# Expert phase: part of the down projection of each shared group moved into the next group's up projection, with the row loads and stores reordered to match

A Trainium2 kernel in raw Bass, reviewed for correctness before it was run.

## The reference

~~~python
import numpy as np
import jax
import jax.numpy as jnp
def _softmax(x, axis=-1):
    return jax.nn.softmax(x, axis=axis)
def _gelu(x):
    return jax.nn.gelu(x, approximate=True)
def _silu(x):
    return jax.nn.silu(x)
def _sigmoid(x):
    return jax.nn.sigmoid(x)
def _layernorm(x, axis=-1, eps=1e-05):
    m = jnp.mean(x, axis=axis, keepdims=True)
    v = jnp.var(x, axis=axis, keepdims=True)
    return (x - m) / jnp.sqrt(v + eps)
def _scatter_add(tgt, idx, src, axis=0):
    return tgt.at[idx].add(src)
def _segment_sum(src, seg, n):
    return jax.ops.segment_sum(src, seg, n)
kernel_name = 'mk_flamingo_gated_d1_seqx_r2_573eb0'
def setup_inputs(seed: int=0):
    np.random.seed(seed)
    _w = jnp.asarray
    def _rec_inputs():
        import jax
        import jax.numpy as jnp
        _rk = jax.random.key(seed)
        x = 0.0003765 + 1 * jax.random.normal(jax.random.fold_in(_rk, 1), (16, 512, 1024), jnp.float32)
        _lenS = 512 - jax.random.randint(jax.random.fold_in(_rk, 7), (16,), 0, max(1, 512 // 4) + 1, jnp.int32)
        _lenS2 = 512 - jax.random.randint(jax.random.fold_in(_rk, 8), (16,), 0, max(1, 512 // 4) + 1, jnp.int32)
        _ctx_2048P = jax.random.normal(jax.random.fold_in(_rk, 11), (16, 16, 1024), jnp.float32)
        _ctx_2048c = jax.random.dirichlet(jax.random.fold_in(_rk, 511), 0.3 * jnp.ones((16,), jnp.float32), (16, 512))
        _ctx_2048t = jnp.einsum('bsk,bkd->bsd', _ctx_2048c, _ctx_2048P)
        _ctx_2048t = _ctx_2048t * jax.lax.rsqrt(jnp.mean(jnp.square(_ctx_2048t)) + 1e-12) * 0.953939
        ctx_2048 = -0.000292821 + 1.00034 * (_ctx_2048t + 0.3 * jax.random.normal(jax.random.fold_in(_rk, 611), (16, 512, 1024), jnp.float32))
        _g = jax.random.normal(jax.random.fold_in(_rk, 9001), (2, 1), jnp.float32)
        _g = jnp.sign(_g) * jnp.maximum(jnp.abs(_g), 1.0) + (_g == 0) * 1.0
        g_xattn = _g[0]
        g_ffn = _g[1]
        return (x, ctx_2048, g_xattn, g_ffn)
    x, ctx_2048, g_xattn, g_ffn = _rec_inputs()
    def _L0_xattn_setup():
        import jax, jax.numpy as jnp
        import numpy as np
        key = jax.random.key(seed)
        k1, k2, k3, k4, k5 = jax.random.split(key, 5)
        B, D_MODEL, L = (2, 512, 1024)
        HEAD_DIM = 8
        H = D_MODEL // HEAD_DIM
        return {'k': jax.random.normal(k1, (B, D_MODEL, L), dtype=jnp.float32), 'v': jax.random.normal(k2, (B, D_MODEL, L), dtype=jnp.float32), 'q': jax.random.normal(k3, (B, D_MODEL, L), dtype=jnp.float32), 'ssm_kernel': jax.random.normal(k4, (H, L), dtype=jnp.float32), 'D': jax.random.normal(k5, (H,), dtype=jnp.float32), 'head_dim': HEAD_DIM}
    _L0_xattn_all = _L0_xattn_setup()
    _L0_xattn_in = {k: v for k, v in _L0_xattn_all.items() if k in ('ssm_kernel', 'D')}
    del _L0_xattn_all
    def _L0_ffn_setup():
        import jax, jax.numpy as jnp
        import numpy as np
        TOP_K = 2
        CAPACITY_FACTOR = 1.0
        def _ffn(x, w1, w2):
            h = x @ w1
            x1, x2 = jnp.split(h, 2, axis=-1)
            return x1 * jax.nn.silu(x2) @ w2
        key = jax.random.key(seed)
        ks = jax.random.split(key, 6)
        B, S, D, F, E_r, E_s = (4, 1024, 1024, 512, 7, 1)
        sc_in = 1.0 / np.sqrt(D)
        sc_mid = 1.0 / np.sqrt(F)
        return {'x': jax.random.normal(ks[0], (B, S, D), dtype=jnp.float32), 'gate_w': jax.random.normal(ks[1], (D, E_r), dtype=jnp.float32) * sc_in, 'expert_bias': jnp.zeros((E_r,), dtype=jnp.float32), 'shared_w1': jax.random.normal(ks[2], (E_s, D, 2 * F), dtype=jnp.float32) * sc_in, 'shared_w2': jax.random.normal(ks[3], (E_s, F, D), dtype=jnp.float32) * sc_mid, 'routed_w1': jax.random.normal(ks[4], (E_r, D, 2 * F), dtype=jnp.float32) * sc_in, 'routed_w2': jax.random.normal(ks[5], (E_r, F, D), dtype=jnp.float32) * sc_mid}
    _L0_ffn_all = _L0_ffn_setup()
    _L0_ffn_in = {k: v for k, v in _L0_ffn_all.items() if k in ('gate_w', 'expert_bias', 'shared_w1', 'shared_w2', 'routed_w1', 'routed_w2')}
    del _L0_ffn_all
    return {'x': x, 'ctx_2048': ctx_2048, 'g_xattn': g_xattn, 'g_ffn': g_ffn, 'L0_xattn_ssm_kernel': _L0_xattn_in['ssm_kernel'], 'L0_xattn_D': _L0_xattn_in['D'], 'L0_ffn_gate_w': _L0_ffn_in['gate_w'], 'L0_ffn_expert_bias': _L0_ffn_in['expert_bias'], 'L0_ffn_shared_w1': _L0_ffn_in['shared_w1'], 'L0_ffn_shared_w2': _L0_ffn_in['shared_w2'], 'L0_ffn_routed_w1': _L0_ffn_in['routed_w1'], 'L0_ffn_routed_w2': _L0_ffn_in['routed_w2']}
def reference(x, ctx_2048, g_xattn, g_ffn, L0_xattn_ssm_kernel, L0_xattn_D, L0_ffn_gate_w, L0_ffn_expert_bias, L0_ffn_shared_w1, L0_ffn_shared_w2, L0_ffn_routed_w1, L0_ffn_routed_w2):
    import jax
    import jax.numpy as jnp
    def _L0_xattn_ref(k, v, q, ssm_kernel, D, head_dim):
        import jax, jax.numpy as jnp
        import numpy as np
        B, HD, L = k.shape
        H = HD // head_dim
        fft_size = 2 * L
        k_ = k.reshape(B, H, head_dim, L)
        v_ = v.reshape(B, H, head_dim, L)
        q_ = q.reshape(B, H, head_dim, L)
        kv = jnp.einsum('bhil,bhjl->bijhl', k_, v_)
        kv_f = jnp.fft.rfft(kv, n=fft_size)
        kernel_f = jnp.fft.rfft(ssm_kernel, n=fft_size)
        y = jnp.fft.irfft(kv_f * kernel_f, n=fft_size)[..., :L]
        out = y + kv * D[None, None, None, :, None]
        out = jnp.einsum('bijhl,bhil->bjhl', out, q_)
        out = jnp.transpose(out, (0, 2, 1, 3)).reshape(B, H * head_dim, L)
        return out.astype(k.dtype)
    def _L0_ffn_ref(x, gate_w, expert_bias, shared_w1, shared_w2, routed_w1, routed_w2):
        import jax, jax.numpy as jnp
        import numpy as np
        TOP_K = 2
        CAPACITY_FACTOR = 1.0
        def _ffn(x, w1, w2):
            h = x @ w1
            x1, x2 = jnp.split(h, 2, axis=-1)
            return x1 * jax.nn.silu(x2) @ w2
        B, S, D = x.shape
        E_r = gate_w.shape[1]
        T = B * S
        capacity = max(1, int(CAPACITY_FACTOR * T / E_r))
        flat_x = x.reshape(T, D)
        shared_sum = jax.vmap(_ffn, in_axes=(None, 0, 0))(flat_x, shared_w1, shared_w2).sum(0)
        gate_logits = flat_x @ gate_w + expert_bias
        aff = jax.nn.sigmoid(gate_logits)
        _, topk_idx = jax.lax.top_k(aff, TOP_K)
        mask = (topk_idx[:, :, None] == jnp.arange(E_r)[None, None, :]).any(axis=1)
        score = jnp.where(mask, aff, -1.0).T
        _, sel_idx = jax.lax.top_k(score, capacity)
        kept = jnp.take_along_axis(mask.T, sel_idx, axis=1)
        w = jnp.where(kept, jnp.take_along_axis(aff.T, sel_idx, axis=1), 0.0)
        inp = flat_x[sel_idx]
        out = jax.vmap(_ffn)(inp, routed_w1, routed_w2)
        routed_sum = jnp.zeros_like(flat_x).at[sel_idx].add(out * w[:, :, None])
        return (shared_sum + routed_sum).reshape(B, S, D)
    x = x + jnp.tanh(g_xattn[0]) * _L0_xattn_ref(ctx_2048, ctx_2048, _layernorm(x, axis=-1), L0_xattn_ssm_kernel, L0_xattn_D, 8)
    x = x + jnp.tanh(g_ffn[0]) * _L0_ffn_ref(_layernorm(x, axis=-1), L0_ffn_gate_w, L0_ffn_expert_bias, L0_ffn_shared_w1, L0_ffn_shared_w2, L0_ffn_routed_w1, L0_ffn_routed_w2)
    return x
_drawn_inputs = setup_inputs
def setup_inputs(seed=0):
    import zlib
    import numpy as np
    out = dict(_drawn_inputs(seed))
    spreads = {'L0_ffn_expert_bias': (0.0, 0.8)}
    factors = {'L0_ffn_gate_w': 7.734,
     'L0_ffn_shared_w1': 5.918,
     'L0_ffn_shared_w2': 5.914,
     'L0_ffn_routed_w1': 7.207,
     'L0_ffn_routed_w2': 7.21}
    for name, (base, spread) in spreads.items():
        noise = np.random.default_rng([zlib.crc32(name.encode()), seed]).standard_normal(out[name].shape)
        drawn = base * np.exp(spread * noise) if base else spread * noise
        out[name] = jnp.asarray(drawn.astype(out[name].dtype))
    for name, factor in factors.items():
        out[name] = (out[name] * factor).astype(out[name].dtype)
    return out
~~~

## The kernel before

This version passed the check below.

Parts that the change does not touch are left out, as marked.

~~~python
import math
import numpy as np
import concourse.bass as bass
from concourse import mybir
from collections import namedtuple
from contextlib import ExitStack
F32 = mybir.dt.float32
F32R = mybir.dt.float32r
I32 = mybir.dt.int32
ALU = mybir.AluOpType
ACT = mybir.ActivationFunctionType
AX = mybir.AxisListType
P = 128
BANK = 512
HD = 8
PAIRS = HD * (HD + 1) // 2
EPS = 1e-5
LN = slice(0, 2)
PAD = 1152
class Pool:
    def __init__(self, nc, ctx, tag):
        self.nc, self.ctx, self.tag = nc, ctx, tag
    def sb(self, name, shape, dt=F32):
        return self.ctx.enter_context(self.nc.sbuf_tensor(f"{self.tag}_{name}", shape, dt))
    def ps(self, name, shape, dt=F32):
        return self.ctx.enter_context(self.nc.psum_tensor(f"{self.tag}_{name}", shape, dt))
    def sem(self, name):
        return self.ctx.enter_context(self.nc.semaphore(f"{self.tag}_{name}"))
# ... lines 29 to 33 left out
def prepare_filters(nc, ssm_kernel, D, filt_hi, filt_lo, z_d, out):
    H, L = ssm_kernel.shape
    T = z_d.shape[0] - P
# ... lines 37 to 68 left out
def gated_conv(nc, x, xT, cT, g_xattn, gate_w, expert_bias, filt_hi, filt_lo, z_d, zT_d, logit_d, out):
    B, S, L = x.shape
    H = S // HD
    NT = L // P
    G = NT // 2
    E = gate_w.shape[1]
    NB = B // 2
    D1 = HD // 2 - 1
    RUN = HD * (D1 + 1)
    QX = HD + D1
    M = G * B
    HALF = L // 2
    assert B * HD == P and H % 2 == 0 and H >= 6 and HD == 8 and RUN + HD // 2 == PAIRS and HALF == BANK
    x_rows = x.rearrange("b (h j) l -> h b j l", j=HD)
    z_rows = z_d[0:B * S, :].rearrange("(b h j) l -> h b j l", b=B, j=HD)
    o_rows = out[0:B * S, :].rearrange("(b h j) l -> h b j l", b=B, j=HD)
    def toeplitz(filt):
        return bass.AP(filt.tensor, 0, [[PAD, H], [1, P], [1, L]])
    t_hi, t_lo = toeplitz(filt_hi), toeplitz(filt_lo)
    with ExitStack() as ctx:
# ... lines 89 to 144 left out
        ROOT = 3
        block = ctx.enter_context(nc.Block())
        def keys_of(half):
            return slice((1 - half) * G, (2 - half) * G)
        def runs(t, half, offset, *dims):
            a = t[:, half * G:(half + 1) * G]
            return bass.AP(a.tensor, a.offset + offset, [a.ap[0], [QX, M], *dims])
        def wait(eng, sem, value):
            if not (isinstance(value, int) and value <= 0):
                eng.wait_ge(sem, value)
        def steady(eng, step):
# ... lines 156 to 163 left out
        def uses(n, u):
            return 8 * (n - u) + 16
        @block.sync
        def _(sp):
# ... lines 168 to 193 left out
            def step(h, u, ahead, back, back2):
                if ahead:
                    load_filter(h + 1, 1 - u)
                if not (isinstance(h, int) and h >= H - 2):
                    load_keys(h + 2)
                if back2:
# ... lines 200 to 218 left out
        def _(pool):
# ... lines 220 to 223 left out
            def roots(k, h):
# ... lines 225 to 227 left out
                pool.wait_ge(told[k], 3 * h + 3)
                wait(pool, xhat_set if k == 0 else z_set, h)
                link(nc.gpsimd.tensor_tensor(root[k][:, 0:1], mv[k][:, 1:2], eps[:, :], ALU.add), 1)
                link(nc.gpsimd.tensor_tensor(root[k][:, 0:1], root[k][:, 0:1], minus_half[:, :], ALU.pow), 2)
# ... lines 232 to 340 left out
        def _(dve):
# ... lines 342 to 360 left out
            def multiply(h, u, half):
# ... lines 362 to 368 left out
                def place(first, *dims):
                    return bass.AP(base.tensor, base.offset + first, [base.ap[0], [HD * HD, M], *dims])
                nc.vector.tensor_tensor(place(0, [HD, D1 + 1], [1, HD]), near,
                                        runs(qx[u], half, 0, [1, D1 + 1], [1, HD]), ALU.mult)
# ... lines 373 to 378 left out
            def add_up(h, half):
# ... lines 380 to 386 left out
                nc.vector.tensor_tensor(oT[half][:, :, :].rearrange("p t (b j) -> p (t b) j", j=HD),
                                        prod[:, :, 0:HD], prod[:, :, HD:2 * HD], ALU.add).then_inc(added, 1)
            def residual(h, u, half):
                cols = slice(half * HALF, (half + 1) * HALF)
                dve.wait_ge(o_turned, 2 * h + half + 1)
# ... lines 392 to 421 left out
            def step(h, u, ahead, back, back2):
                if back:
                    residual(h - 1, 1 - u, 0)
                    multiply(h - 1, 1 - u, 1)
                if ahead:
# ... lines 427 to 434 left out
                if back:
                    residual(h - 1, 1 - u, 1)
                multiply(h, u, 0)
                add_up(h, 0)
# ... lines 439 to 441 left out
            steady(dve, step)
            residual(H - 1, 1, 0)
            multiply(H - 1, 1, 1)
            add_up(H - 1, 1)
            logits(H - 2)
            residual(H - 1, 1, 1)
            logits(H - 1)
        @block.tensor
        def _(pe):
# ... lines 451 to 522 left out
            gates(H - 1)
Grp = namedtuple("Grp", "kind k tile at nt u n i")
def experts(nc, zT_d, z_d, logit_d, list_d, g_ffn, shared_w1, shared_w2, routed_w1, routed_w2, out,
            capacity, slots, H):
    D, F2 = shared_w1.shape[1:]
    F = F2 // 2
    E = routed_w1.shape[0]
    C, FC = D // P, F // P
    PARTS = (4, 3, 3)
    PER = sum(PARTS)
    NG = len(PARTS)
    M = slots // PER
    TILES = E * PER
    GT = 4
    GS = H // GT
    HALF = D // 2
    B = P // HD
    T = B * H * HD
    S = H * HD
    BITS = 30
    assert slots == PER * M and M <= P and HALF <= BANK and H % (2 * GT) == 0 and GT * P <= BANK
    assert PER % 2 == 0 and E % 2 == 1 and E >= 5 and E * H <= BANK
    o_rows = out[0:T, :].rearrange("(b h j) l -> h b j l", b=B, j=HD)
    list_of = [list_d, nc.dram_tensor("list_e", (E * slots + P, 2), I32).ap()]
    def rows_of(n):
        return list_of[n][0:E * slots, :].rearrange("(r q) c -> q r c", q=M)
    with ExitStack() as ctx:
        m = Pool(nc, ctx, "moe")
# ... lines 551 to 557 left out
        zin = [m.sb(f"zin{t}", [P, D]) for t in range(2)]
        zh = m.sb("zh", [P, C, GT * P], F32R)
        zl = m.sb("zl", [P, C, GT * P], F32R)
        act_s = m.sb("act_s", [P, GT * P])
        hid = m.sb("hid", [P, GT * P])
        hh = [m.sb(f"hh{u}", [P, FC, GT * P], F32R) for u in range(2)]
        hl = [m.sb(f"hl{u}", [P, FC, GT * P], F32R) for u in range(2)]
        y = [m.sb(f"y{t}", [P, D]) for t in range(2)]
        ident = m.sb("ident", [P, P])
# ... lines 567 to 596 left out
        def carve(area):
            at = [0]
            def piece(*shape):
# ... lines 600 to 602 left out
                flat = area[:, at[0] - n:at[0]]
                return flat if len(shape) == 1 else flat.rearrange("p (a b) -> p a b", a=shape[0])
            return piece
        early = [carve(a) for a in (y[0], y[1])]
        logit, beat, itok, iexp = early[0](H, E), early[0](E, H), early[0](H), early[0](E)
        rank, row, col, rb, cb = early[1](E, H), *(early[1](P) for _ in range(4))
        itok, iexp = itok.bitcast(I32), iexp.bitcast(I32)
        pay_flat = pay[:, :, :, :].rearrange("p h n c -> p (h n c)")
# ... lines 611 to 661 left out
        def wait(eng, sem, value):
            if not (isinstance(value, int) and value <= 0):
                eng.wait_ge(sem, value)
        BIG = float(1 << 22)
        SCORE_STEPS = 13 + 3 * (E - 1)
        BIT_STEPS = 6
        STEPS = list(range(BITS)) + ["compare", "scan ties", "scan ties on", "keep", "scan kept", "scan kept on",
                                     "number", "first", "second", "weigh", "no second", "no first"]
        EACH = 2 * (FC - 1)
        PLACES = [["scores"]] + [STEPS[a:a + EACH] for a in range(0, len(STEPS), EACH)] + [[]]
        LEAD = len(PLACES)
        assert LEAD == 9 and GS >= LEAD + 3 and (GS - 1 - LEAD) % 2 == 0
        def shared(k):
            return Grp("shared", k, GT * k, 0, GT, k % 2 if isinstance(k, int) else None, 0, k if isinstance(k, int) else 2)
        def routed_group(n, k0, u0, i):
            at = sum(PARTS[:i])
            return Grp("routed", k0 + i, PER * (n - 1) + (H + at), at, PARTS[i], (u0 + i) % 2, n, i)
        def expert_groups(n, u0):
            return [routed_group(n, NG * (n - 1) + GS, u0, i) for i in range(NG)]
        def schedule(eng, group):
            def row(groups, before, behind):
                chain = [before, *groups, behind]
                for a in range(1, len(chain) - 1):
                    group(chain[a - 1], chain[a], chain[a + 1])
            def pair(k):
                return [shared(k)._replace(u=1), shared(k + 1)._replace(u=0)]
            lead = [shared(k) for k in range(LEAD)]
            row(lead, None, shared(LEAD))
            with eng.Fori(LEAD // 2, GS // 2 - 1) as p:
                row(pair(2 * p + 1), shared(2 * p)._replace(u=0), shared(2 * p + 3)._replace(u=1))
            firsts = expert_groups(1, 0)
            row([shared(GS - 1), *firsts], shared(GS - 2), expert_groups(2, 1)[0])
            with eng.Fori(0, (E - 3) // 2) as q:
                both = expert_groups(2 * q + 2, 1) + expert_groups(2 * q + 3, 0)
                row(both, expert_groups(2 * q + 1, 0)[-1], expert_groups(2 * q + 4, 1)[0])
            ends = expert_groups(E - 1, 1) + expert_groups(E, 0)
            row(ends, expert_groups(E - 2, 0)[-1], None)
        def width(grp):
            return P if grp.kind == "shared" else M
        def turnover(cur, nxt):
            return nxt is not None and nxt.kind == "routed" and nxt.i == 0
        def slot_at(grp, t):
            return (grp.at + t) % 2
        def round_at(grp, t):
            if grp.kind == "shared":
                return GT // 2 * grp.k + t // 2
            return PER // 2 * (grp.n - 1) + (grp.at + t) // 2
        def window(prev, nxt):
            halves = [("half", t, b) for t in range(prev.nt) for b in range(2)] if prev else []
            tiles = nxt.nt if nxt else 0
            order = []
            for a in range(max(len(halves), 1)):
                order += [("tile", t, None) for t in range(tiles) if t * max(len(halves), 1) // tiles == a]
                order += halves[a:a + 1]
            return order
        def block_cols(j, b):
            return slice(b * F + j * P, b * F + (j + 1) * P)
        @block.sync
        def _(sp):
            def load_pair(n, j, src):
                if j < 2:
                    wait(sp, w2h_set, FC * n)
                    wait(sp, w2l_set, FC * n)
                else:
                    sp.wait_ge(w1h_set, 2 * FC * n + 2 * (j - 1))
                    sp.wait_ge(w1l_set, 2 * FC * n + 2 * (j - 1))
                for b in range(2):
                    sp.dma_start(raw1[j % 2][:, :, b, :],
                                 src[:, block_cols(j, b)].rearrange("(c p) f -> p c f", p=P)).then_inc(w1_in[j], 16)
            def load_w2(n, src):
                sp.wait_ge(w1h_set, 2 * FC * (n + 1))
                sp.wait_ge(w1l_set, 2 * FC * (n + 1))
                sp.dma_start(raw2, src.rearrange("(c p) n -> p c n", p=P)).then_inc(w2_in, 16)
            def load_z(k, t):
                wait(sp, zh_set, GT * k + (t - 1))
                wait(sp, zl_set, GT * k + (t - 1))
                sp.dma_start(zin[t % 2][:, :], zT_d[GT * k + t].rearrange("p c n -> p (c n)")).then_inc(z_in[t % 2], 16)
            def residual(k, t):
                wait(sp, stored[t % 2], 16 * (GT // 2 * k + t // 2))
                sp.dma_start(y[t % 2][:, :], o_rows[GT * k + t]).then_inc(res_in[t % 2], 16)
            def store(k, t):
                sp.wait_ge(y_set, 2 * (GT * k + t) + 2)
                sp.dma_start(o_rows[GT * k + t], y[t % 2][:, :]).then_inc(stored[t % 2], 16)
            load_z(0, 0)
            load_pair(0, 0, shared_w1[0])
            load_z(0, 1)
            sp.dma_start(logit, logit_d).then_inc(logit_in, 16)
            sp.dma_start(g[:, :], g_ffn.rearrange("(a e) -> a e", a=1).to_broadcast([P, 1])).then_inc(const, 16)
            load_pair(0, 1, shared_w1[0])
            load_z(0, 2)
            load_z(0, 3)
            load_pair(0, 2, shared_w1[0])
            load_pair(0, 3, shared_w1[0])
            load_z(1, 0)
            load_z(1, 1)
            sp.wait_ge(list_made, 4)
            for n in range(2):
                sp.dma_start(rows_of(n), lists[0][:, :, :].bitcast(I32)).then_inc(list_init, 16)
            load_w2(0, shared_w2[0])
            sp.wait_ge(rdone, SCORE_STEPS)
            residual(0, 0)
            residual(0, 1)
            load_z(1, 2)
            load_z(1, 3)
            load_z(2, 0)
            load_z(2, 1)
            def shared_rows(k):
                load_z(k + 1, 2)
                load_z(k + 1, 3)
                store(k - 1, 0)
                residual(k - 1, 2)
                store(k - 1, 1)
                residual(k - 1, 3)
                load_z(k + 2, 0)
                load_z(k + 2, 1)
                store(k - 1, 2)
                residual(k, 0)
                store(k - 1, 3)
                residual(k, 1)
            with sp.Fori(1, LEAD) as k:
                shared_rows(k)
            sp.wait_ge(routed, 1)
            load_pair(1, 0, routed_w1[0])
            load_pair(1, 1, routed_w1[0])
            with sp.Fori(LEAD, GS - 2) as k:
                shared_rows(k)
            load_z(GS - 1, 2)
            load_z(GS - 1, 3)
            for t in range(4):
                store(GS - 3, t)
                if t < 2:
                    residual(GS - 3, t + 2)
                else:
                    residual(GS - 2, t - 2)
            for t in range(4):
                store(GS - 2, t)
                if t < 2:
                    residual(GS - 2, t + 2)
                    load_pair(1, t + 2, routed_w1[0])
                else:
                    residual(GS - 1, t - 2)
            load_w2(1, routed_w2[0])
            for t in range(4):
                store(GS - 1, t)
                if t < 2:
                    residual(GS - 1, t + 2)
            for t in range(2):
                sp.wait_ge(stored[t], 16 * (GT // 2 * GS))
                sp.sem_inc(y_free[t], 1)
            with sp.Fori(2, E + 1) as n:
                for j in range(FC):
                    load_pair(n, j, routed_w1[n - 1])
                load_w2(n, routed_w2[n - 1])
        @block.gpsimd
        def _(pool):
            for number, pattern, base_, up_ in ((irow, [[0, P]], 0, 1), (icol, [[1, P]], 0, 0),
                                               (itok, [[HD, H]], 0, 1), (iexp, [[slots, E]], 0, 0)):
                nc.gpsimd.iota(number, pattern, base=base_, channel_multiplier=up_).then_inc(numbered, 1)
            identity_steps(nc, pool, ident, made)
            nc.gpsimd.iota(tokens[:, :], [[0, TILES]], base=T, channel_multiplier=1).then_inc(list_made, 1)
            nc.gpsimd.memset(lists[0][:, :, 1], 0.0).then_inc(list_made, 1)
            pool.wait_ge(list_made, 2)
            nc.gpsimd.tensor_copy(lists[0][:, :, 0], tokens[:, :]).then_inc(list_made, 1)
            nc.gpsimd.tensor_copy(nobody[:, :], tokens[:, :]).then_inc(list_made, 1)
            pool.wait_ge(list_init, 32)
            pool.wait_ge(routed, 1)
            def scatter_column(h):
                for n in range(2):
                    wait(pool, scattered[n], h * 16)
                    pool.sem_inc(passed, 1)
                    nc.gpsimd.tensor_copy(stage_i[n][:, :], slot_of[:, bass.ds(h, 1), n:n + 1].rearrange("p a b -> p (a b)")).then_inc(staged, 1)
                    nc.gpsimd.tensor_copy(stage_p[n][:, :], pay[:, bass.ds(h, 1), n, :].rearrange("p a b -> p (a b)")).then_inc(staged, 1)
                    pool.wait_ge(staged, h * 4 + (2 * n + 2))
                    pool.sem_inc(passed, 1)
                    nc.gpsimd.indirect_dma_start(list_of[n], bass.IndirectOffsetOnAxis(stage_i[n][:, 0:1], 0),
                                                 stage_p[n][:, :], None).then_inc(scattered[n], 16)
            scatter_column(0)
            with pool.Fori(1, H) as h:
                scatter_column(h)
            for n in range(2):
                pool.wait_ge(scattered[n], 16 * H)
# ... lines 843 to 852 left out
            def gather(grp, t):
                r = PER * (grp.n - 1) + (grp.at + t)
                s = slot_at(grp, t)
                if isinstance(r, int) and r < 2:
                    pool.wait_ge(zh_set, H + (r - 1))
                    pool.wait_ge(zl_set, H + (r - 1))
                else:
                    pool.wait_ge(z_turned, r - 1)
                pool.sem_inc(passed, 1)
# ... lines 862 to 878 left out
            def rows(back, ahead, beyond):
                for t in range(2, ahead.nt if ahead else 0):
                    gather(ahead, t)
                for t in range(back.nt if back else 0):
                    scatter(back, t)
                for t in range(2 if beyond else 0):
                    gather(beyond, t)
            def around(groups, before, behind):
                chain = [before, *groups, *behind]
                for a in range(1, len(groups) + 1):
                    rows(chain[a - 1], chain[a + 1], chain[a + 2])
            def after_next(n):
                return expert_groups(n + 1, 0)[0:2]
            one = expert_groups(1, 0)
            gather(one[0], 0)
# ... lines 894 to 896 left out
            for t in range(2):
                pool.wait_ge(stored[t], 16 * (GT // 2 * GS))
            two = expert_groups(2, 0)
            rows(one[0], one[2], two[0])
# ... lines 901 to 908 left out
        def _(act):
# ... lines 910 to 914 left out
            def w2_high(grp, c):
                if c == 0:
                    act.wait_ge(w2_in, 16 * (grp.n + 1))
                    if grp.kind == "routed":
                        act.wait_ge(down, 2 * (grp.tile - PARTS[0]))
                nc.scalar.activation(w2h[:, c, :], raw2[:, c, :], ACT.Copy).then_inc(w2h_set, 1)
            def split(grp, t):
                w = width(grp)
                cols = slice(t * w, (t + 1) * w)
                if grp.kind == "shared":
                    act.wait_ge(z_in[slot_at(grp, t)], 16 * round_at(grp, t) + 16)
                    nc.scalar.activation(zh[:, :, cols], zin[slot_at(grp, t)][:, :].rearrange("p (c n) -> p c n", c=C),
                                         ACT.Copy).then_inc(zh_set, 1)
                else:
                    act.wait_ge(z_turned, PER * (grp.n - 1) + (grp.at + t + 1))
                    nc.scalar.activation(zh[:, :, cols].rearrange("p (b c) n -> p b c n", b=2),
                                         psT[:, :, 0:C // 2 * w].rearrange("p b (c n) -> p b c n", n=w),
                                         ACT.Copy).then_inc(zh_set, 1)
            def swish(grp, j):
                w = width(grp) * grp.nt
                act.wait_ge(up_gate, FC * grp.k + (j + 1))
                wait(act, gated, FC * grp.k + j)
                nc.scalar.activation(act_s[:, 0:w], ps1[j % 2][:, 1, 0:w], ACT.Silu).then_inc(silu, 1)
            def high(grp, j):
                w = width(grp) * grp.nt
                act.wait_ge(gated, FC * grp.k + (j + 1))
                nc.scalar.activation(hh[grp.u][:, j, 0:w], hid[:, 0:w], ACT.Copy).then_inc(hh_set, 1)
            def group(prev, cur, nxt):
                for j in range(FC):
                    swish(cur, j)
                    if cur.i == 1 and j == 0:
                        for c in range(FC):
                            w2_high(cur, c)
                    high(cur, j)
                if nxt:
                    act.wait_ge(up, FC * cur.k + FC)
                    for t in range(nxt.nt):
                        split(nxt, t)
                        if turnover(cur, nxt) and t == 1:
                            w1_high(nxt.n, 0)
                    if turnover(cur, nxt):
                        for j in range(1, FC):
                            w1_high(nxt.n, j)
            zero = shared(0)
            split(zero, 0)
            w1_high(0, 0)
            for t in range(1, GT):
                split(zero, t)
            for j in range(1, FC):
# ... lines 964 to 971 left out
        def _(dve):
# ... lines 973 to 1015 left out
            def find_bit(i):
# ... lines 1017 to 1028 left out
                step(v.tensor_copy(thr[:, :].bitcast(F32), keep[:, :]), BIT_STEPS)
            def scan_columns(what, strides):
                if strides[0] == 1:
                    link(v.tensor_copy(scan[0], what))
                for d in strides:
                    link(v.tensor_copy(scan[1], scan[0]))
                    link(v.tensor_tensor(scan[0][:, :, d:H], scan[1][:, :, d:H], scan[1][:, :, 0:H - d], ALU.add))
            def scan_ends(what):
                link(v.tensor_copy(scan[1], scan[0][:, :, H - 1:H].to_broadcast([P, E, H])))
                v.tensor_tensor(scan[0], scan[0], what, ALU.subtract).then_inc(counted, 1)
            def weigh(which, of, n):
                link(v.tensor_tensor(cmp, of, which.unsqueeze(1).to_broadcast([P, E, H]), ALU.is_equal))
# ... lines 1041 to 1051 left out
            strides = [1 << n for n in range((H - 1).bit_length())]
            split_at = len(strides) // 2
            def route(step):
                if not isinstance(step, str):
# ... lines 1056 to 1114 left out
            def split(grp, t):
                w = width(grp)
                cols = slice(t * w, (t + 1) * w)
                dve.wait_ge(zh_set, grp.tile + (t + 1))
                if grp.kind == "shared":
                    nc.vector.tensor_tensor(zl[:, :, cols], zin[slot_at(grp, t)][:, :].rearrange("p (c n) -> p c n", c=C),
                                            zh[:, :, cols].bitcast(F32), ALU.subtract).then_inc(zl_set, 1)
                else:
                    nc.vector.tensor_tensor(zl[:, :, cols].rearrange("p (b c) n -> p b c n", b=2),
                                            psT[:, :, 0:C // 2 * w].rearrange("p b (c n) -> p b c n", n=w),
                                            zh[:, :, cols].rearrange("p (b c) n -> p b c n", b=2).bitcast(F32),
                                            ALU.subtract).then_inc(zl_set, 1)
            def gate_up(grp, j):
                w = width(grp) * grp.nt
                dve.wait_ge(silu, FC * grp.k + (j + 1))
                dve.wait_ge(up, FC * grp.k + (j + 1))
                wait(dve, hl_set, FC * grp.k + j)
                nc.vector.tensor_tensor(hid[:, 0:w], ps1[j % 2][:, 0, 0:w], act_s[:, 0:w], ALU.mult).then_inc(gated, 1)
            def low(grp, j):
                w = width(grp) * grp.nt
                dve.wait_ge(hh_set, FC * grp.k + (j + 1))
                nc.vector.tensor_tensor(hl[grp.u][:, j, 0:w], hid[:, 0:w], hh[grp.u][:, j, 0:w].bitcast(F32),
                                        ALU.subtract).then_inc(hl_set, 1)
            def result(grp, t, half):
                s = slot_at(grp, t)
                dve.wait_ge(down, 2 * (grp.tile + t) + (half + 1))
                cols = slice(half * HALF, (half + 1) * HALF)
                if grp.kind == "shared":
                    dve.wait_ge(res_in[s], 16 * round_at(grp, t) + 16)
                    nc.vector.scalar_tensor_tensor(out=y[s][:, cols], in0=ps2[:, half, 0:HALF], scalar=tg[:, 0:1],
                                                   in1=y[s][:, cols], op0=ALU.mult, op1=ALU.add).then_inc(y_set, 1)
                else:
                    r = PER * (grp.n - 1) + (grp.at + t)
                    dve.wait_ge(y_free[s], round_at(grp, t) + 1)
                    nc.vector.tensor_scalar(y[s][0:M, cols], ps2[0:M, half, 0:HALF], scale[:, bass.ds(r, 1)],
                                            None, ALU.mult).then_inc(y_set, 1)
            def weights_listed():
                dve.wait_ge(merged, 2)
                nc.vector.tensor_scalar(scale[:, :], scale[:, :], tg[0:M, 0:1], None, ALU.mult).then_inc(scaled, 1)
                dve.wait_ge(scaled, 1)
            def group(prev, cur, nxt):
                places = PLACES[cur.k] if cur.kind == "shared" and isinstance(cur.k, int) and cur.k < LEAD else []
                for j in range(FC):
                    gate_up(cur, j)
                    low(cur, j)
                    if cur.i == 1 and j == 0:
                        for c in range(FC):
                            w2_low(cur, c)
                    for step in places[2 * j:2 * j + 2]:
                        route(step)
                if cur.kind == "routed" and isinstance(cur.n, int) and cur.n == 1 and cur.i == 1:
                    weights_listed()
                turning = turnover(cur, nxt)
                for what, t, half in window(prev, nxt):
                    if what == "tile":
                        split(nxt, t)
                        if turning and t == 1:
                            w1_low(nxt.n, 0)
                        if turning and t == nxt.nt - 1:
                            w1_low(nxt.n, 1)
                    else:
                        result(prev, t, half)
                if turning:
                    for j in range(2, FC):
                        w1_low(nxt.n, j)
            zero = shared(0)
            split(zero, 0)
            w1_low(0, 0)
            for t in range(1, GT):
                split(zero, t)
            for j in range(1, FC):
                w1_low(0, j)
            dve.wait_ge(gate, 1)
            schedule(dve, group)
            for t in range(PARTS[-1]):
                for half in range(2):
                    result(expert_groups(E, 0)[-1], t, half)
        @block.tensor
        def _(pe):
            def turn(grp, t):
                r = PER * (grp.n - 1) + (grp.at + t)
                s = slot_at(grp, t)
                pe.wait_ge(z_got[s], 16 * round_at(grp, t) + 16)
                if not (isinstance(r, int) and r == 0):
                    pe.wait_ge(zh_set, grp.tile + t)
                    pe.wait_ge(zl_set, grp.tile + t)
                for c in range(C):
                    cc = c % (C // 2)
                    last = nc.tensor.transpose(psT[:, c // (C // 2), cc * M:(cc + 1) * M],
                                               zin[s][0:M, c * P:(c + 1) * P], ident[0:M, 0:M])
                last.then_inc(z_turned, 1)
            def first_product(grp, j, b):
                w = width(grp) * grp.nt
                w += w % 2
                acc = ps1[j % 2][:, b, 0:w]
                cols = block_cols(j, b)
                for c in range(C):
                    nc.tensor.matmul(acc, w1h[:, c, cols], zh[:, c, 0:w], start=(c == 0), stop=False)
                    nc.tensor.matmul(acc, w1h[:, c, cols], zl[:, c, 0:w], start=False, stop=False)
                    last = nc.tensor.matmul(acc, w1l[:, c, cols], zh[:, c, 0:w], start=False, stop=(c == C - 1))
                last.then_inc(up_gate if b == 1 else up, 1)
            def second_product(grp, t, half):
                w = width(grp)
                if t == 0 and half == 0:
                    pe.wait_ge(hh_set, FC * grp.k + FC)
                    pe.wait_ge(hl_set, FC * grp.k + FC)
# ... lines 1221 to 1228 left out
                    nc.tensor.matmul(acc, hh[grp.u][:, f, rows], w2h[:, f, cols], start=(f == 0), stop=False)
                    nc.tensor.matmul(acc, hh[grp.u][:, f, rows], w2l[:, f, cols], start=False, stop=False)
                    last = nc.tensor.matmul(acc, hl[grp.u][:, f, rows], w2h[:, f, cols],
                                            start=False, stop=(f == FC - 1))
                last.then_inc(down, 1)
            def tally():
                nc.tensor.matmul(psC, ones[:, :], count[:, :], start=True, stop=True).then_inc(tallied, 1)
            def rank_tokens(what):
                def flat(a):
                    return a.rearrange("p e h -> p (e h)")
                nc.tensor.matmul(psR, under[:, :], flat(what), start=True, stop=False)
                nc.tensor.matmul(psR, same[:, :], flat(scan[0]), start=False, stop=False)
                nc.tensor.matmul(psR, before[:, :], flat(scan[1]), start=False, stop=True).then_inc(ranked, 1)
            def sum_partitions(step):
                if not isinstance(step, str):
                    pe.wait_ge(counted, step + 1)
                    tally()
                elif step == "compare":
                    pe.wait_ge(counted, BITS + 1)
                    tally()
                elif step == "scan ties on":
                    pe.wait_ge(counted, BITS + 2)
                    rank_tokens(ties)
                elif step == "scan kept on":
                    pe.wait_ge(counted, BITS + 3)
                    rank_tokens(slot)
            def group(prev, cur, nxt):
                places = PLACES[cur.k] if cur.kind == "shared" and isinstance(cur.k, int) and cur.k < LEAD else []
                pe.wait_ge(zh_set, cur.tile + cur.nt)
                pe.wait_ge(zl_set, cur.tile + cur.nt)
                left = list(places)
                for j in range(FC):
                    if cur.i == 0:
                        pe.wait_ge(w1h_set, 2 * FC * cur.n + 2 * (j + 1))
                        pe.wait_ge(w1l_set, 2 * FC * cur.n + 2 * (j + 1))
                    wait(pe, gated, FC * cur.k + (j - 1))
                    for b in (1, 0):
                        first_product(cur, j, b)
                        if j > 0 and left:
                            sum_partitions(left.pop(0))
                for what, t, half in window(prev, nxt):
                    if what == "tile":
                        if nxt.kind == "routed":
                            turn(nxt, t)
                    else:
                        second_product(prev, t, half)
                assert not left
            pe.wait_ge(made, 2)
            schedule(pe, group)
            last = expert_groups(E, 0)[-1]
            for t in range(last.nt):
                for half in range(2):
                    second_product(last, t, half)
def build(nc, x, xT, cT, g_xattn, g_ffn, ssm_kernel, D, gate_w, expert_bias, shared_w1, shared_w2,
          routed_w1, routed_w2, out):
    B, S, L = x.shape
    H, T, E = S // HD, B * S, gate_w.shape[1]
    capacity = max(1, T // E)
    slots = -(-capacity // 10) * 10
    def scratch(name, shape, dt=F32):
        return nc.dram_tensor(name, shape, dt).ap()
    filt_hi, filt_lo = scratch("filt_hi", (H, PAD)), scratch("filt_lo", (H, PAD))
    z_d = scratch("z_d", (T + P, L))
    zT_d = scratch("zT_d", (H, P, L // P, P))
    logit_d = scratch("logit_d", (P, H, E))
    list_d = scratch("list_d", (E * slots + P, 2), I32)
    prepare_filters(nc, ssm_kernel, D, filt_hi, filt_lo, z_d, out)
    gated_conv(nc, x, xT, cT, g_xattn, gate_w, expert_bias, filt_hi, filt_lo, z_d, zT_d, logit_d, out)
    experts(nc, zT_d, z_d, logit_d, list_d, g_ffn, shared_w1, shared_w2, routed_w1, routed_w2,
            out, capacity, slots, H)
_INS = ["x", "xT", "cT", "g_xattn", "g_ffn", "L0_xattn_ssm_kernel", "L0_xattn_D", "L0_ffn_gate_w",
        "L0_ffn_expert_bias", "L0_ffn_shared_w1", "L0_ffn_shared_w2", "L0_ffn_routed_w1", "L0_ffn_routed_w2"]
def head_tiles(a):
    B, S, L = a.shape
    return a.reshape(B, S // HD, HD, L // P, P).transpose(1, 4, 3, 0, 2).reshape(S // HD, P, L // P, B * HD)
def kernel(**inputs):
    import concourse.bacc as bacc
    from concourse.bass_utils import run_bass_kernel_spmd
    nc = bacc.Bacc("TRN2", target_bir_lowering=False, num_devices=1)
    laid = {name: np.asarray(a) for name, a in inputs.items()}
    laid["xT"] = head_tiles(laid["x"])
    laid["cT"] = head_tiles(laid["ctx_2048"][:, :, ::-1])
    arrays, args = {}, []
    for name in _INS:
        a = np.ascontiguousarray(laid[name])
        arrays[f"in_{name}"] = a
        args.append(nc.dram_tensor(f"in_{name}", a.shape, mybir.dt.from_np(a.dtype), kind="ExternalInput").ap())
    B, S, L = laid["x"].shape
    out = nc.dram_tensor("out_0", (B * S + P, L), F32, kind="ExternalOutput").ap()
    build(nc, *args, out)
    r = run_bass_kernel_spmd(nc, [arrays], core_ids=[0])
    return np.ascontiguousarray(r.results[0]["out_0"][:B * S].reshape(B, S, L))
~~~

## The change

In the shared-expert phase, the second products of a group all ran in the window after the next group's first products. The change issues the first two of the four tiles after column block `FC - 2` of the next group, on both the tensor and vector engines, so that residual loads and stores spread over the group and the closing window is shorter. `window` drops the halves already done. The sync queue now issues the first two stores and residual loads of a group before the next z loads, and the last two pairs of the first routed `w1` load move to the later tiles.

~~~diff
--- before.py
+++ after.py
@@ -705,10 +705,12 @@
         def round_at(grp, t):
             if grp.kind == "shared":
                 return GT // 2 * grp.k + t // 2
             return PER // 2 * (grp.n - 1) + (grp.at + t) // 2
+        def early(prev):
+            return [("half", t, b) for t in range(GT // 2) for b in range(2)] if prev and prev.kind == "shared" else []
         def window(prev, nxt):
-            halves = [("half", t, b) for t in range(prev.nt) for b in range(2)] if prev else []
+            halves = [("half", t, b) for t in range(prev.nt) for b in range(2)][len(early(prev)):] if prev else []
             tiles = nxt.nt if nxt else 0
             order = []
             for a in range(max(len(halves), 1)):
                 order += [("tile", t, None) for t in range(tiles) if t * max(len(halves), 1) // tiles == a]
@@ -765,14 +767,14 @@
             load_z(1, 3)
             load_z(2, 0)
             load_z(2, 1)
             def shared_rows(k):
-                load_z(k + 1, 2)
-                load_z(k + 1, 3)
                 store(k - 1, 0)
                 residual(k - 1, 2)
                 store(k - 1, 1)
                 residual(k - 1, 3)
+                load_z(k + 1, 2)
+                load_z(k + 1, 3)
                 load_z(k + 2, 0)
                 load_z(k + 2, 1)
                 store(k - 1, 2)
                 residual(k, 0)
@@ -784,22 +786,24 @@
             load_pair(1, 0, routed_w1[0])
             load_pair(1, 1, routed_w1[0])
             with sp.Fori(LEAD, GS - 2) as k:
                 shared_rows(k)
+            store(GS - 3, 0)
+            residual(GS - 3, 2)
+            store(GS - 3, 1)
+            residual(GS - 3, 3)
             load_z(GS - 1, 2)
             load_z(GS - 1, 3)
-            for t in range(4):
-                store(GS - 3, t)
-                if t < 2:
-                    residual(GS - 3, t + 2)
-                else:
-                    residual(GS - 2, t - 2)
+            store(GS - 3, 2)
+            residual(GS - 2, 0)
+            store(GS - 3, 3)
+            residual(GS - 2, 1)
             for t in range(4):
                 store(GS - 2, t)
                 if t < 2:
                     residual(GS - 2, t + 2)
-                    load_pair(1, t + 2, routed_w1[0])
                 else:
+                    load_pair(1, t, routed_w1[0])
                     residual(GS - 1, t - 2)
             load_w2(1, routed_w2[0])
             for t in range(4):
                 store(GS - 1, t)
@@ -1161,8 +1165,11 @@
                         for c in range(FC):
                             w2_low(cur, c)
                     for step in places[2 * j:2 * j + 2]:
                         route(step)
+                    if j == FC - 2:
+                        for what, t, half in early(prev):
+                            result(prev, t, half)
                 if cur.kind == "routed" and isinstance(cur.n, int) and cur.n == 1 and cur.i == 1:
                     weights_listed()
                 turning = turnover(cur, nxt)
                 for what, t, half in window(prev, nxt):
@@ -1265,8 +1272,11 @@
                     for b in (1, 0):
                         first_product(cur, j, b)
                         if j > 0 and left:
                             sum_partitions(left.pop(0))
+                    if j == FC - 2:
+                        for what, t, half in early(prev):
+                            second_product(prev, t, half)
                 for what, t, half in window(prev, nxt):
                     if what == "tile":
                         if nxt.kind == "routed":
                             turn(nxt, t)
~~~

## The check

The check is the build for the chip, then a run in the instruction-level simulator with its race detector on. The run must end, and the outputs must be finite and agree with the reference within bounds. The ways it can end:

A. it passes
B. a data race: two accesses to the same memory (SBUF, PSUM or DRAM) that nothing orders, a PSUM bank conflict among them
C. a semaphore race: a wait that different increments can meet, or an increment or clear that is not ordered with a wait and can change what the wait sees
D. deadlock or hang: instructions wait on each other for ever, whether the build finds the cycle, the simulator stops, or the run times out
E. NaN or inf turns up in an output or on the way
F. wrong values: finite, but they differ from the reference by more than the check allows
G. a read of memory that was never written or still holds another tile's data, or an access out of bounds
H. the build refuses the kernel: no space, an operand or instruction that the hardware rules do not allow, or a check of the builder such as low-precision accumulation
I. the chip stops the program with an error

## The review, before the run

Sizes: F = 512, so FC = 4. H = 64, GT = 4, GS = 16, EACH = 6, LEAD = 9. `early(prev)` gives four halves, (0,0), (0,1), (1,0), (1,1), run after j = 2 whenever prev is shared.

**Checked and found safe**
- Order of `down` and `y_set`: tiles 0 and 1 come early and tiles 2 and 3 in the window, on both engines. The counts keep their order.
- Name `early`: the list of carvers is used for the visible carving before the function rebinds the name. No visible later line indexes it.
- `hh`/`hl`: second products now run sooner. Group k+1 rewrites the buffer only after PE work that follows them.
- `w2` turnover: `act.wait_ge(down, 2 * (grp.tile - PARTS[0]))` is `down >= 128`, which is every shared product.
- Shared(0) and `w2`: it is converted at j = 0 of group 1, before the early products need it.
- Sync queue, steady state: `load_z(k+1, 2)` needs split (k+1, 0), the first window entry. Residuals (k-1, 2) and (k-1, 3) are issued before it and depend only on early results. `load_z(k+2, 1)` needs split (k+1, 3), which follows result (3,0), whose residual is already issued.
- Sync tail: `load_pair(1, 2)` needs w1 counts of 10, made at tile 1. `load_pair(1, 3)` needs 12, made at tile 3. Both residuals needed on the way are issued earlier.
- Routed groups: `early` is empty, so only the shared-to-routed boundary changes. Its tiles fall at 0, 1 and 2 of four halves on both engines.

**Least trusted: the early block against the routing steps**

`ps2` is indexed by `half` only, so it holds two results. The early block issues four. Product (1,0) overwrites the bank that result (0,0) reads, so PE must wait there for `y_set`. That wait lies in lines left out, but nothing else could have ordered the pair before the change.

On DVE, the early results come after this loop:

`for step in places[2 * j:2 * j + 2]: route(step)`

At j = 2 these are places 4 and 5. On PE, places are popped one iteration later by `if j > 0 and left: sum_partitions(left.pop(0))`. Places 0 and 1 go at j = 1, places 2 and 3 at j = 2, and places 4 and 5 at j = 3. PE's early second products stand before j = 3.

Group 0 has no prev, so take group 1. Its places are bits 0 to 5.
1. PE finishes j = 2 with four tallies done, then issues second products (0,0) and (0,1) of shared(0).
2. At (1,0) PE needs result (0,0), that is `y_set >= 1`. No result has run yet, so `y_set` is 0.
3. DVE at j = 2 runs `route(4)` and `route(5)`. `find_bit` ends by writing `thr` from `keep`, so each bit needs its count summed over partitions. Even if bit 4's wait were deferred, the trial for bit 5 needs bit 4's decision, hence the fifth tally.
4. The fifth tally sits after `first_product(cur, 3, 1)`, behind the blocked (1,0).
5. DVE reaches `result(prev, 0, 0)` only after both routes.

PE therefore waits for DVE's `y_set`, and DVE waits for PE's `tallied`. ACT and the sync queue cannot break the cycle. `store(0, 0)` waits for the same `y_set`, and `load_z(1, *)` is already served.

The old code had no such cycle. All second products followed j = 3, so all six tallies were issued before PE needed any result. Running the early results before the j = 2 routes would remove the cycle.

A data race before this point is unlikely, since every moved access keeps its own waits. Numerics are unchanged.

Chances: A 4%, B 2%, C 1%, D 90%, E 0.5%, F 1%, G 0.5%, H 1%, I 0%.

Forecast: D

## The result

The version deadlocked.

~~~text
DeadlockException: Deadlock detected!
simulate(): machine quiescent with 47 timeline(s) still parked — deadlock:
  core 0 I-18331: parked on SemWait { wait: SyncWait { sync_type: semaphore, id: 178, ant_name: Some("moe_y_set"), wait_mode: sem_ge_reg, wait_value: None, wait_reg: Some("SP_tmp_4040") }, receive_overhead_ns: 0 }
  core 0 I-4463: parked on SemWait { wait: SyncWait { sync_type: semaphore, id: 154, ant_name: Some("moe_routed"), wait_mode: sem_ge_imm, wait_value: Some(1), wait_reg: None }, receive_overhead_ns: 8 }
  core 0 I-5399: parked on SemWait { wait: SyncWait { sync_type: semaphore, id: 171, ant_name: Some("moe_up_gate"), wait_mode: sem_ge_imm, wait_value: Some(8), wait_reg: None }, receive_overhead_ns: 4 }
  core 0 I-6636: parked on SemWait { wait: SyncWait { sync_type: semaphore, id: 152, ant_name: Some("moe_tallied"), wait_mode: sem_ge_imm, wait_value: Some(5), wait_reg: None }, receive_overhead_ns: 7 }
  core 0 I-6638: parked on DeviceAcquire { device: Engine { engine: DVE, component: WAIT_STAGE }, role: OTHER, parts: DeviceParts { mask: 65535, mode: 0 } }
  core 0 I-6640: parked on DeviceAcquire { device: Engine { engine: DVE, component: WAIT_STAGE }, role: OTHER, parts: DeviceParts { mask: 65535, mode: 0 } }
  core 0 I-6642: parked on DeviceAcquire { device: Engine { engine: DVE, component: WAIT_STAGE }, role: OTHER, parts: DeviceParts { mask: 65535, mode: 0 } }
  core 0 I-6644: parked on DeviceAcquire { device: Engine { engine: DVE, component: WAIT_STAGE }, role: OTHER, parts: DeviceParts { mask: 65535, mode: 0 } }
  core 0 I-6646: parked on DeviceAcquire { device: Engine { engine: DVE, component: WAIT_STAGE }, role: OTHER, parts: DeviceParts { mask: 65535, mode: 0 } }
  core 0 I-6647: parked on DeviceAcquire { device: Engine { engine: DVE, component: WAIT_STAGE }, role: OTHER, parts: DeviceParts { mask: 65535, mode: 0 } }
  core 0 I-6649: parked on DeviceAcquire { device: Engine { engine: DVE, component: WAIT_STAGE }, role: OTHER, parts: DeviceParts { mask: 65535, mode: 0 } }
  core 0 I-9623: parked on DeviceAcquire { device: Engine { engine: PE, component: WAIT_STAGE }, role: OTHER, parts: DeviceParts { mask: 65535, mode: 0 } }
  core 0 I-9623: parked on SemWait { wait: SyncWait { sync_type: semaphore, id: 178, ant_name: Some("moe_y_set"), wait_mode: sem_ge_imm, wait_value: Some(1), wait_reg: None }, receive_overhead_ns: 29 }
  core 0 I-9624: parked on DeviceAcquire { device: Engine { engine: PE, component: WAIT_STAGE }, role: OTHER, parts: DeviceParts { mask: 65535, mode: 0 } }
[cut]
~~~

## The repair

A later version passed the same check. Against the failing version:

~~~diff
--- before.py
+++ after.py
@@ -1158,23 +1158,23 @@
                 dve.wait_ge(scaled, 1)
             def group(prev, cur, nxt):
                 places = PLACES[cur.k] if cur.kind == "shared" and isinstance(cur.k, int) and cur.k < LEAD else []
                 for j in range(FC):
                     gate_up(cur, j)
                     low(cur, j)
                     if cur.i == 1 and j == 0:
                         for c in range(FC):
                             w2_low(cur, c)
-                    for step in places[2 * j:2 * j + 2]:
-                        route(step)
                     if j == FC - 2:
                         for what, t, half in early(prev):
                             result(prev, t, half)
+                    for step in places[2 * j:2 * j + 2]:
+                        route(step)
                 if cur.kind == "routed" and isinstance(cur.n, int) and cur.n == 1 and cur.i == 1:
                     weights_listed()
                 turning = turnover(cur, nxt)
                 for what, t, half in window(prev, nxt):
                     if what == "tile":
                         split(nxt, t)
                         if turning and t == 1:
                             w1_low(nxt.n, 0)
                         if turning and t == nxt.nt - 1:
~~~

## Which parts matter

Each of these was run through the same check:

- only the part of the repair at lines 1167 to 1168 (from `for step in places[2 * j:2 * j + 2]:`) of the failing version: deadlocked, as before
- only the part of the repair at lines 1172 to 1172 (from `if cur.kind == "routed" and isinstance(cur.n, int) and cur.n == 1 and `) of the failing version: was refused by the build ("AssertionError:  /   line 685, in row: group(chain[a - 1], chain[a], chain[a + 1]) /   line 1173, in group: route(step)")

## Why

**The fault.** The fault is one ordering in the vector engine's `group`. The early results stand after the routing steps of the same `j`:

`for step in places[2 * j:2 * j + 2]:`
`    route(step)`
`if j == FC - 2:`
`    for what, t, half in early(prev):`
`        result(prev, t, half)`

The tensor engine has them the other way round. A step routed at one `j` gets its partition sum from `if j > 0 and left: sum_partitions(left.pop(0))`, which runs one `j` later. Its early products stand at the end of `j == FC - 2`, so they come before the sums that belong to the vector engine's steps of that same `j`.

**The cycle.** FC is 4, so the early block falls at `j` = 2. Group 0 has no `prev`. The first group with an early block is group 1, whose places are `STEPS[0:6]`, bits 0 to 5.

Tensor engine, in code order:
1. Tallies 1 and 2 at `j` = 1, tallies 3 and 4 at `j` = 2.
2. Early second products (0,0), (0,1), then (1,0). `ps2` is indexed by `half`, so (1,0) reuses the bank that result (0,0) reads. This is where `moe_y_set` >= 1 fits.
3. `first_product(cur, 3, 1)`, then tally 5.

Vector engine, in code order:
1. `gate_up` and `low` at `j` = 2.
2. `route(4)` and `route(5)`, among which stands the wait for `moe_tallied` >= 5.
3. `result(prev, 0, 0)`, the first increment of `y_set`.

The tensor engine waits at its step 2 for the vector engine's step 3. The vector engine waits at its step 2 for the tensor engine's step 3. Neither can pass.

**The tool's message.** I-6636 is parked on `moe_tallied` at 5, with later instructions held at the DVE `WAIT_STAGE`. I-9623 is parked on `moe_y_set` at 1, at the PE. The wait for `moe_up_gate` at 8 fits `FC * grp.k + (j + 1)` with k = 1 and j = 3. It shows that the product before tally 5 has not finished. The register wait on `moe_y_set` by `SP_tmp_4040` fits `store(0, 0)`, and `moe_routed` waits for routing to end. These three are victims, not members of the cycle.

Before the change, the second products issued in group 1 all came in the window after `j` = 3, so all six of its tallies preceded any wait there for a result.

**The repair.** It moves the `for step` loop below the early results. Result (0,0) then no longer stands behind `route(4)` and `route(5)`. It needs second product (0,0), which the tensor engine issues before it blocks, and the load `residual(0, 0)`, which the sync queue issues before its loop. `y_set` rises, the early products finish, `j` = 3 runs, and tally 5 arrives for the routing. The wait edge that closed the cycle is gone, so this cures the fault and does not merely silence the check.

The two parts are halves of one move. Deleting the old loop alone removes all routing; that run also deadlocked. With no route step run, the tensor engine's `counted` waits have nothing visible to meet them. The sync queue's `sp.wait_ge(rdone, SCORE_STEPS)`, which stands before z loads that group 1 needs, probably stops the kernel even earlier. The lines that raise `rdone` are left out and that run's message is not shown, so this is not settled. Adding the loop alone routes every step twice, and the build refused that with an assertion at `route(step)`. Only the two together passed.

The rest of the change is untouched in the version that passed: the reordered `shared_rows`, the unrolled tail, the moved `load_pair(1, t, routed_w1[0])`, `window`, and the tensor engine's early block. None of it had to change.

**Not settled.** The lines that hold the two decisive waits are left out. Which of `route(4)` and `route(5)` carries the wait for 5 is therefore not visible. Either place gives the same cycle.

## On a chip

It would hang on a chip too: two engines each wait on a semaphore that only a later instruction of the other raises. The Trainium skill, "TensorE: Matmul & The Clock Gate", says that the vector engine's queue is strict FIFO and that matmuls stay in program order, and its page "Debugging Trainium Hangs" lists an unsatisfiable set of semaphore waits as a cause of kernel hangs. No chip run is shown.

## The review in hindsight

The review was right, in letter and in cause. The deciding step was to write out both engines' code order for group 1 with numbers: four tallies done by the end of `j` = 2, product (1,0) needing `y_set >= 1`, and the fifth tally behind `first_product(cur, 3, 1)`. The printed waits, `moe_y_set` at 1 and `moe_tallied` at 5, are the two it named. The remedy it offered, early results before the `j` = 2 routes, is the repair that passed.

One line among its safe findings is loose: "Routed groups: `early` is empty, so only the shared-to-routed boundary changes. Its tiles fall at 0, 1 and 2 of four halves on both engines." `early` goes by `prev`, so it is not empty in the first routed group, whose `prev` is the last shared group. The boundary also has two changed windows. In the one where `nxt` is the first routed group there are four tiles, one before each of the four halves. Both engines call the same `window`, so the conclusion that their orders agree still holds, and the forecast did not rest on it.

## What to carry to other kernels

When work is moved earlier on two engines at once, write out each engine's full order around the new place, including unrelated jobs interleaved there, such as the routing steps here. If one engine handles a side job one iteration later than the other, a block put at the end of the same iteration can fall on opposite sides of that job's handshake. Count how many results fit in the shared buffer before the producer must wait, and check that the consumer reaches the first release without needing anything the producer issues after that wait.
